# A change to a kernel

A Trainium2 kernel in Tile. Each change is traced through the code before it is run; then its result is given, and at the end why.

## The inputs

The reference program's inputs, by name, type and shape:

~~~text
x: float32 [8, 512, 256]
itok_B_0_7: int32 [8]
condB_tauraws: float32 [8]
cond_256: float32 [8, 64]
condB_bn2: float32 [8]
cond_1024: float32 [8, 256]
L0_cond_weight: float32 [8, 256, 256]
L0_cond_bias: float32 [8, 256]
L0_attn_Wq: float32 [256, 256]
L0_attn_Wk: float32 [256, 256]
L0_attn_Wv: float32 [256, 256]
L0_attn_Wo: float32 [256, 256]
L0_attn_G1: float32 [256, 16]
L0_attn_G2: float32 [16, 256]
L0_attn_gamma: float32 [256]
L0_attn_beta: float32 [256]
L0_attn_theta: float32 [16, 1, 16]
L0_cond2_tau_ctx: float32 []
L0_cond2_Wg: float32 [256, 512]
L0_cond2_bg: float32 [256]
L0_cond2_Wn1: float32 [64, 256]
L0_cond2_bn1: float32 [64]
L0_cond2_Wsoma: float32 [256, 256]
L0_cond2_bsoma: float32 [256]
L0_cond2_Wtemp: float32 [256, 256]
L0_cond2_btemp: float32 [256]
L0_cond2_Wout: float32 [256, 256]
L0_cond2_gamma: float32 [256]
L0_cond2_beta: float32 [256]
L0_ffn_w_gate: float32 [1024, 256]
L0_ffn_w_up: float32 [1024, 256]
L0_ffn_w_down: float32 [256, 1024]
~~~

## The kernel

This version passes the check below.

~~~python
from contextlib import ExitStack
import concourse.bass as bass
import concourse.tile as tile
from concourse import mybir
from concourse.masks import make_identity
from concourse._compat import with_exitstack
F32 = mybir.dt.float32
BF = mybir.dt.bfloat16
I32 = mybir.dt.int32
AF = mybir.ActivationFunctionType
ALU = mybir.AluOpType
AX = mybir.AxisListType
P = 128
EPS = 1e-5
MAGIC = 12582912.0
TWO_PI_1 = 6.28125
TWO_PI_2 = 0.001934051513671875
TWO_PI_3 = 1.2556659146e-06
INV_TWO_PI = 0.15915494309189535
HALF_PI = 1.5707963267948966
PI_BELOW = 3.1415925
@with_exitstack
def adaln_attn_ffn_kernel(ctx: ExitStack, tc: tile.TileContext, a: dict, out: bass.AP):
    nc = tc.nc
    x = a["x"]
    B, T, C = x.shape
    NT = T // P
    KC = C // P
    NS = a["weightT"].shape[0]
    H, HD = 16, 16
    NG = 4
    D = a["blend"].shape[0]
    HN = a["wn1T"].shape[1]
    INNER = a["w_gateT"].shape[1]
    KI = INNER // P
    cp = ctx.enter_context(tc.tile_pool(name="const", bufs=1))
    ps = ctx.enter_context(tc.tile_pool(name="ps", bufs=5, space=bass.MemoryType.PSUM))
    ps_e = ctx.enter_context(tc.tile_pool(name="ps_e", bufs=1, space=bass.MemoryType.PSUM))
    ps_o = ctx.enter_context(tc.tile_pool(name="ps_o", bufs=1, space=bass.MemoryType.PSUM))
    p1 = ctx.enter_context(tc.tile_pool(name="p1", bufs=1))
    p2 = ctx.enter_context(tc.tile_pool(name="p2", bufs=2))
    p3 = ctx.enter_context(tc.tile_pool(name="p3", bufs=3))
    def bank(name, dtype=F32):
        return ps.tile([P, 512 if dtype == F32 else 1024], dtype, tag="ps", name=name)
    ident = cp.tile([P, P], F32, name="ident")
    make_identity(nc, ident)
    ident_bf = cp.tile([P, P], BF, name="ident_bf")
    nc.vector.tensor_copy(ident_bf, ident)
    ones = cp.tile([P, P], F32, name="ones")
    nc.vector.memset(ones, 1.0)
    eps_col = cp.tile([P, 1], F32, name="eps_col")
    nc.vector.memset(eps_col, EPS)
    tri = cp.tile([P, P], F32, name="tri")
    nc.gpsimd.affine_select(
        out=tri, in_=ones, pattern=[[1, P]], compare_op=ALU.is_ge, fill=0.0, base=0, channel_multiplier=-1
    )
    bdmask = cp.tile([P, 4 * HD], F32, name="bdmask")
    nc.vector.memset(bdmask, 0.0)
    for j in range(4):
        nc.vector.memset(bdmask[32 * j : 32 * (j + 1), j * HD : (j + 1) * HD], 1.0)
    sid_t = cp.tile([1, B], I32, name="sid_t")
    nc.sync.dma_start(sid_t, a["sid"].rearrange("(o n) -> o n", o=1))
    def load_input(b):
        xs = p2.tile([P, NT, C], F32, tag="x", name=f"x_{b}")
        nc.sync.dma_start(xs, x[b].rearrange("(t p) c -> p t c", p=P))
        sid = nc.sync.value_load(sid_t[0:1, b : b + 1], min_val=0, max_val=NS - 1)
        wt = p2.tile([P, KC, C], F32, tag="wt", name=f"wt_{b}")
        nc.sync.dma_start(
            wt,
            a["weightT"].rearrange("s (k p) o -> s p k o", p=P)[bass.ds(sid, 1)].rearrange("s p k o -> (s p) k o"),
        )
        bt = p2.tile([P, KC], F32, tag="bt", name=f"bt_{b}")
        nc.sync.dma_start(bt, a["biasT"][bass.ds(sid, 1)].rearrange("s p k -> (s p) k"))
        return xs, wt, bt
    first_input = load_input(0)
    def load_w(name, src, pool=cp, tag=None, eng=nc.scalar):
        rows, cols = src.shape
        t = pool.tile([P, rows // P, cols], F32, tag=tag or name, name=name)
        eng.dma_start(t, src.rearrange("(k p) n -> p k n", p=P))
        return t
    def load_row(name, src):
        t = cp.tile([P, src.shape[0]], F32, name=name)
        nc.scalar.dma_start(t, src.partition_broadcast(P))
        return t
    theta_c = cp.tile([P, NG], F32, name="theta_c")
    nc.scalar.dma_start(theta_c, a["theta_c"])
    wdup = {}
    for n in ("wq", "wk"):
        raw = load_w(n + "_raw", a[n], p2, "gate")
        t = cp.tile([P, KC, H, 2, HD], F32, name=n + "_d")
        for e in range(2):
            nc.gpsimd.tensor_copy(t[:, :, :, e, :], raw.rearrange("p k (h d) -> p k h d", d=HD))
        wdup[n] = t.rearrange("p k h e d -> p k (h e d)")
    wv = load_w("wv", a["wv"])
    wo = load_w("wo", a["wo"])
    g1 = load_w("g1", a["g1"])
    g2 = cp.tile([HD, C], F32, name="g2")
    nc.scalar.dma_start(g2, a["g2"])
    gamma_a = load_row("gamma_a", a["gamma_a"])
    beta_a = load_row("beta_a", a["beta_a"])
    cs = cp.tile([P, NG, T], F32, name="cs")
    pos = p1.tile([P, T], F32, tag="h1", name="pos")
    nc.gpsimd.iota(pos, pattern=[[1, T]], base=0, channel_multiplier=0, allow_small_or_imprecise_dtypes=True)
    row_i = p1.tile([P, 1], I32, tag="row_i", name="row_i")
    nc.gpsimd.iota(row_i, pattern=[[0, 1]], base=0, channel_multiplier=1)
    nc.vector.tensor_scalar(row_i, row_i, 16, None, ALU.bitwise_and)
    is_cos = p1.tile([P, 1], F32, tag="is_cos", name="is_cos")
    nc.vector.tensor_scalar(is_cos, row_i, -1.0 / 16.0, 1.0, ALU.mult, ALU.add)
    quarter = p1.tile([P, 1], F32, tag="quarter", name="quarter")
    nc.vector.tensor_scalar(quarter, is_cos, 0.25, None, ALU.mult)
    half_pi = p1.tile([P, 1], F32, tag="half_pi", name="half_pi")
    nc.vector.tensor_scalar(half_pi, is_cos, HALF_PI, None, ALU.mult)
    for g in range(NG):
        ang = p2.tile([P, T], F32, tag="kT", name=f"ang_{g}")
        nc.vector.tensor_scalar(ang, pos, theta_c[:, g : g + 1], None, ALU.mult)
        turns = p2.tile([P, T], F32, tag="qT", name=f"turns_{g}")
        nc.vector.tensor_scalar(turns, ang, INV_TWO_PI, quarter, ALU.mult, ALU.add)
        nc.vector.tensor_scalar(turns, turns, MAGIC, -MAGIC, ALU.add, ALU.add)
        for part in (TWO_PI_1, TWO_PI_2, TWO_PI_3):
            nc.vector.scalar_tensor_tensor(ang, turns, -part, ang, ALU.mult, ALU.add)
        nc.vector.tensor_scalar(ang, ang, half_pi, PI_BELOW, ALU.add, ALU.min)
        nc.vector.tensor_scalar(ang, ang, -PI_BELOW, None, ALU.max)
        nc.scalar.activation(cs[:, g, :], ang, AF.Sin)
    vz_bufs = []
    for i in range(2):
        vz = cp.tile([P, NT, H // 2, 4, HD], F32, name=f"vz{i}")
        nc.gpsimd.memset(vz, 0.0)
        vz_bufs.append(vz)
    def chunk(t):
        return slice(t * P, (t + 1) * P)
    def layer_stats(src, mv_row):
        st = p3.tile([P, nc.vector.BN_STATS_DIM], F32, tag="bn", name="bn")
        nc.vector.bn_stats(st, src)
        nc.vector.bn_aggr(mv_row, st)
    def layer_rstd(mv, name):
        r = p2.tile([P, NT], F32, tag="rstd", name=name)
        nc.scalar.activation(r, mv[:, :, 1], AF.Sqrt, bias=eps_col)
        nc.vector.reciprocal(r, r)
        return r
    def attention(b, xs, wt, bt, done):
        xT = p1.tile([P, KC, T], F32, tag="xog", name=f"xT_{b}")
        for k in range(KC):
            pt = bank(f"pxT_{b}_{k}")
            for t in range(NT):
                nc.tensor.transpose(pt[:, chunk(t)], xs[:, t, chunk(k)], ident)
            nc.scalar.copy(xT[:, k, :], pt)
        yT = p1.tile([P, KC, T], F32, tag="yT", name=f"yT_{b}")
        for o in range(KC):
            py = bank(f"py_{b}_{o}")
            for k in range(KC):
                nc.tensor.matmul(py, wt[:, k, chunk(o)], xT[:, k, :], start=k == 0, stop=k == KC - 1)
            nc.scalar.activation(yT[:, o, :], py, AF.Identity, bias=bt[:, o : o + 1])
        nc.gpsimd.tensor_add(xs, xs, beta_a.unsqueeze(1).to_broadcast([P, NT, C]))
        vz = vz_bufs[b % 2]
        for t in range(0, NT, 2):
            pv = bank(f"pv_{b}_{t}").rearrange("p (t c) -> p t c", t=2)
            for u in range(2):
                for k in range(KC):
                    nc.tensor.matmul(
                        pv[:, u, :], yT[:, k, chunk(t + u)], wv[:, k, :], start=k == 0, stop=k == KC - 1
                    )
            for u in range(2):
                nc.scalar.copy(vz[:, t + u, :, 0:4:3, :], pv[:, u, :].rearrange("p (a e d) -> p a e d", e=2, d=HD))
        yield
        aT = p1.tile([P, KC, T], F32, tag="aT", name=f"aT_{b}")
        for g in range(NG):
            qk = []
            for n in ("wk", "wq"):
                pq = bank(f"p{n}_{b}_{g}")
                for k in range(KC):
                    nc.tensor.matmul(pq, wdup[n][:, k, chunk(g)], yT[:, k, :], start=k == 0, stop=k == KC - 1)
                sg = p2.tile([P, T], F32, tag="sg", name=f"sg{n}_{b}_{g}")
                nc.scalar.activation(sg, pq, AF.Sigmoid)
                nc.vector.tensor_mul(sg, pq, sg)
                dst = p2.tile([P, T], F32, tag=n[1] + "T", name=f"{n[1]}T_{b}_{g}")
                nc.gpsimd.tensor_mul(dst, sg, cs[:, g, :])
                qk.append(dst)
            kT, qT = qk
            pk = bank(f"pk_{b}_{g}")[:, : (NT - 1) * P]
            for c in range(NT - 1):
                nc.tensor.transpose(pk[:, chunk(c)], kT[:, chunk(c)], ident)
            kt = p2.tile([P, (NT - 1) * P], F32, tag="kt", name=f"kt_{b}_{g}")
            nc.scalar.copy(kt, pk)
            pst = bank(f"pst_{b}_{g}")[:, : (NT - 1) * 64].rearrange("p (c f) -> p c f", f=64)
            for c in range(NT - 1):
                nc.tensor.matmul(
                    pst[:, c, :], kt[:, chunk(c)], vz[:, c, 2 * g : 2 * g + 2, 0:4:3, :], start=True, stop=True
                )
            st = p2.tile([P, NT - 1, 64], F32, tag="st", name=f"st_{b}_{g}")
            nc.vector.tensor_mul(st, pst, bdmask.unsqueeze(1).to_broadcast([P, NT - 1, 64]))
            for c in range(1, NT - 1):
                nc.gpsimd.tensor_add(st[:, c, :], st[:, c, :], st[:, c - 1, :])
            if g % 2 == 0:
                po = ps_o.tile([P, T], F32, tag="po", name=f"po_{b}_{g}")
            for hh in range(2):
                pe = ps_e.tile([P, 2, T], F32, tag="pe", name=f"pe_{b}_{g}_{hh}")
                for c in range(NT):
                    for e in range(2):
                        r = slice(32 * (2 * hh + e), 32 * (2 * hh + e) + 32)
                        nc.tensor.matmul(pe[:, e, chunk(c)], kT[r, chunk(c)], qT[r, chunk(c)], start=True, stop=True)
                et = p2.tile([P, 2 * NT, P], F32, tag="et", name=f"et_{b}_{g}_{hh}")
                nc.vector.tensor_mul(
                    et,
                    pe.rearrange("p e (c n) -> p (e c) n", n=P),
                    tri.unsqueeze(1).to_broadcast([P, 2 * NT, P]),
                )
                q0 = 32 * (2 * (g % 2) + hh)
                for c in range(NT):
                    dst = po[q0 : q0 + 32, chunk(c)]
                    if c:
                        nc.tensor.matmul(
                            dst, st[:, c - 1, 32 * hh : 32 * hh + 32], qT[:, chunk(c)], start=True, stop=False
                        )
                    for e in range(2):
                        nc.tensor.matmul(
                            dst,
                            vz[:, c, 2 * g + hh, 2 * e : 2 * e + 2, :].rearrange("p e d -> p (e d)"),
                            et[:, e * NT + c, :],
                            start=c == 0 and e == 0,
                            stop=e == 1,
                        )
            if g % 2 == 1:
                nc.scalar.copy(aT[:, g // 2, :], po)
            yield
        pg = bank(f"pg_{b}")
        for k in range(KC):
            nc.tensor.matmul(pg[:HD, :], g1[:, k, :], yT[:, k, :], start=k == 0, stop=k == KC - 1)
        g1T = p1.tile([HD, T], F32, tag="g1T", name=f"g1T_{b}")
        nc.scalar.copy(g1T, pg[:HD, :])
        og = p1.tile([P, NT, C], F32, tag="xog", name=f"og_{b}")
        mv = p2.tile([P, NT, 2], F32, tag="mv", name=f"mv_{b}")
        for t in range(0, NT, 2):
            pgt = bank(f"pgt_{b}_{t}").rearrange("p (t c) -> p t c", t=2)
            for u in range(2):
                nc.tensor.matmul(pgt[:, u, :], g1T[:, chunk(t + u)], g2, start=True, stop=True)
            gate = p2.tile([P, 2, C], F32, tag="gate", name=f"gate_{b}_{t}")
            nc.scalar.activation(gate, pgt, AF.Sigmoid)
            pw = bank(f"pw_{b}_{t}").rearrange("p (t c) -> p t c", t=2)
            for u in range(2):
                for k in range(KC):
                    nc.tensor.matmul(
                        pw[:, u, :], aT[:, k, chunk(t + u)], wo[:, k, :], start=k == 0, stop=k == KC - 1
                    )
            nc.vector.tensor_mul(og[:, t : t + 2, :], pw, gate)
            for u in range(2):
                layer_stats(og[:, t + u, :], mv[:, t + u, :])
            yield
        rstd = layer_rstd(mv, f"rstd_a{b}")
        x2 = p2.tile([P, NT, C], F32, tag="x2", name=f"x2_{b}")
        for t in range(NT):
            nc.vector.scalar_tensor_tensor(
                og[:, t, :], og[:, t, :], mv[:, t, 0:1], gamma_a, ALU.subtract, ALU.mult
            )
            nc.vector.scalar_tensor_tensor(
                x2[:, t, :], og[:, t, :], rstd[:, t : t + 1], xs[:, t, :], ALU.mult, ALU.add
            )
        done.append(x2)
    w = {}
    def setup_cond2():
        for n in ("wgT", "wn1T", "wsomaT", "wtempT", "woutT"):
            w[n] = load_w(n, a[n], eng=nc.gpsimd)
        for n in ("bg", "gamma_c", "beta_c"):
            w[n] = load_row(n, a[n])
        w["wn2"] = cp.tile([HN + 1, D], F32, name="wn2")
        nc.gpsimd.dma_start(w["wn2"][:HN, :], a["wn2T"])
        nc.gpsimd.dma_start(w["wn2"][HN : HN + 1, :], a["bn2"].rearrange("(o d) -> o d", o=1))
        w["bn1"] = cp.tile([HN, 1], F32, name="bn1")
        nc.gpsimd.dma_start(w["bn1"], a["bn1"].rearrange("(p o) -> p o", o=1))
        for n in ("bsoma", "btemp"):
            w[n] = cp.tile([P, KC], F32, name=n)
            nc.gpsimd.dma_start(w[n], a[n])
        def softplus(tau, shape, name):
            e = p1.tile(shape, F32, tag=name + "_e", name=name + "_e")
            nc.vector.scalar_tensor_tensor(e, tau, -1.0, tau, ALU.mult, ALU.max)
            nc.scalar.activation(e, e, AF.Exp, scale=-1.0)
            nc.scalar.activation(e, e, AF.Ln, bias=1.0)
            sp = cp.tile(shape, F32, name=name)
            nc.vector.scalar_tensor_tensor(sp, tau, 0.0, e, ALU.max, ALU.add)
            return sp
        tau = p1.tile([P, D + 1], F32, tag="tau", name="tau")
        nc.gpsimd.dma_start(tau, a["taus"].partition_broadcast(P))
        tau_d = p1.tile([D, 1], F32, tag="tau_d", name="tau_d")
        nc.gpsimd.dma_start(tau_d, a["taus"][:D].rearrange("(p o) -> p o", o=1))
        sp = softplus(tau, [P, D + 1], "sp")
        nsp = cp.tile([P, D + 1], F32, name="nsp")
        nc.vector.tensor_scalar(nsp, sp, -1.0, None, ALU.mult)
        sp_d = softplus(tau_d, [D, 1], "sp_d")
        nsp_d = cp.tile([D, 1], F32, name="nsp_d")
        nc.vector.tensor_scalar(nsp_d, sp_d, -1.0, None, ALU.mult)
        w["alpha"] = cp.tile([P, 1], F32, name="alpha")
        nc.scalar.activation(w["alpha"], nsp[:, D : D + 1], AF.Exp)
        lag = p1.tile([P, P], F32, tag="lag", name="lag")
        nc.gpsimd.iota(lag, pattern=[[1, P]], base=0, channel_multiplier=-1, allow_small_or_imprecise_dtypes=True)
        nc.vector.tensor_scalar(lag, lag, 0.0, None, ALU.max)
        w["decay"] = cp.tile([P, D, P], F32, name="decay")
        for d in range(D):
            nc.scalar.activation(w["decay"][:, d, :], lag, AF.Exp, scale=nsp[:, d : d + 1])
        nc.gpsimd.tensor_mul(w["decay"], w["decay"], tri.unsqueeze(1).to_broadcast([P, D, P]))
        left = p1.tile([P, 1], F32, tag="left", name="left")
        nc.gpsimd.iota(left, pattern=[[0, 1]], base=P - 1, channel_multiplier=-1, allow_small_or_imprecise_dtypes=True)
        w["tail"] = cp.tile([P, D], F32, name="tail")
        nc.vector.tensor_scalar(w["tail"], nsp[:, :D], left, None, ALU.mult)
        nc.scalar.activation(w["tail"], w["tail"], AF.Exp)
        ahead = p1.tile([D, P], F32, tag="ahead", name="ahead")
        nc.gpsimd.iota(ahead, pattern=[[1, P]], base=1, channel_multiplier=0, allow_small_or_imprecise_dtypes=True)
        w["head"] = cp.tile([D, P], F32, name="head")
        nc.scalar.activation(w["head"], ahead, AF.Exp, scale=nsp_d)
        w["over"] = cp.tile([D, 1], F32, name="over")
        nc.scalar.activation(w["over"], nsp_d, AF.Exp, scale=float(P))
        bw = cp.tile([P, D, C], F32, name="bw")
        nc.gpsimd.dma_start(
            bw.rearrange("p d c -> p (d c)"), a["blend"].rearrange("d c -> (d c)").partition_broadcast(P)
        )
        red = p1.tile([P, C], F32, tag="red", name="red")
        nc.vector.tensor_reduce(red, bw.rearrange("p d c -> p c d"), AX.X, ALU.max)
        nc.vector.tensor_sub(bw, bw, red.unsqueeze(1).to_broadcast([P, D, C]))
        nc.scalar.activation(bw, bw, AF.Exp)
        nc.vector.tensor_reduce(red, bw.rearrange("p d c -> p c d"), AX.X, ALU.add)
        nc.vector.reciprocal(red, red)
        nc.vector.tensor_mul(bw, bw, red.unsqueeze(1).to_broadcast([P, D, C]))
        w["bw"] = bw
        w["bw_d"] = cp.tile([D, C], F32, name="bw_d")
        for d in range(D):
            nc.sync.dma_start(w["bw_d"][d : d + 1, :], bw[0:1, d, :])
    def cond2(b, x2):
        xT = p1.tile([P, KC, T], F32, tag="x2T", name=f"x2T_{b}")
        cT = p1.tile([P, KC, T], F32, tag="cT", name=f"cT_{b}")
        for k in range(KC):
            pt = bank(f"px2T_{b}_{k}")
            for t in range(NT):
                nc.tensor.transpose(pt[:, chunk(t)], x2[:, t, chunk(k)], ident)
            nc.scalar.copy(xT[:, k, :], pt)
            nc.vector.tensor_tensor_scan(
                cT[:, k, :], w["alpha"].to_broadcast([P, T]), xT[:, k, :], 0.0, ALU.mult, ALU.add
            )
        ph = bank(f"ph_{b}")
        for k in range(KC):
            nc.tensor.matmul(ph[:HN, :], w["wn1T"][:, k, :], xT[:, k, :], start=k == 0, stop=k == KC - 1)
        h1 = p1.tile([HN + 1, T], F32, tag="h1", name=f"h1_{b}")
        nc.gpsimd.memset(h1[HN : HN + 1, :], 1.0)
        nc.scalar.activation(h1[:HN, :], ph[:HN, :], AF.Gelu, bias=w["bn1"])
        soma = p1.tile([P, KC, T], F32, tag="soma", name=f"soma_{b}")
        for o in range(KC):
            pso = bank(f"pso_{b}_{o}")
            for k in range(KC):
                nc.tensor.matmul(pso, w["wsomaT"][:, k, chunk(o)], xT[:, k, :], start=k == 0, stop=k == KC - 1)
            nc.scalar.activation(soma[:, o, :], pso, AF.Gelu, bias=w["bsoma"][:, o : o + 1])
        pm = bank(f"pm_{b}")[:, : NT * D].rearrange("p (t d) -> p t d", t=NT)
        for t in range(NT):
            nc.tensor.matmul(pm[:, t, :], h1[:, chunk(t)], w["wn2"], start=True, stop=True)
        mod = p2.tile([P, NT, D], F32, tag="mod", name=f"mod_{b}")
        nc.scalar.activation(mod, pm, AF.Sigmoid)
        nc.vector.tensor_scalar(mod, mod, 0.5, None, ALU.add)
        modt = p2.tile([P, NT, D], F32, tag="modt", name=f"modt_{b}")
        nc.gpsimd.tensor_mul(modt, mod, w["tail"].unsqueeze(1).to_broadcast([P, NT, D]))
        gated = p1.tile([P, NT, C], F32, tag="gated", name=f"gated_{b}")
        for t in range(0, NT, 2):
            pwg = bank(f"pwg_{b}_{t}").rearrange("p (t c) -> p t c", t=2)
            for u in range(2):
                for k in range(2 * KC):
                    src = xT if k < KC else cT
                    nc.tensor.matmul(
                        pwg[:, u, :],
                        src[:, k % KC, chunk(t + u)],
                        w["wgT"][:, k, :],
                        start=k == 0,
                        stop=k == 2 * KC - 1,
                    )
            gt = gated[:, t : t + 2, :]
            nc.vector.tensor_add(gt, pwg, w["bg"].unsqueeze(1).to_broadcast([P, 2, C]))
            nc.scalar.activation(gt, gt, AF.Sigmoid)
            nc.vector.tensor_mul(gt, gt, x2[:, t : t + 2, :])
        carry = p1.tile([D, NT, C], F32, tag="carry", name=f"carry_{b}")
        nc.gpsimd.memset(carry[:, 0, :], 0.0)
        for t in range(NT - 1):
            pc = bank(f"pc_{b}_{t}")[:D, :C]
            nc.tensor.matmul(pc, modt[:, t, :], gated[:, t, :], start=True, stop=True)
            if t == 0:
                nc.vector.tensor_mul(carry[:, 1, :], pc, w["bw_d"])
            else:
                fresh = p2.tile([D, C], F32, tag="fresh", name=f"fresh_{b}_{t}")
                nc.vector.tensor_mul(fresh, pc, w["bw_d"])
                nc.vector.scalar_tensor_tensor(
                    carry[:, t + 1, :], carry[:, t, :], w["over"], fresh, ALU.mult, ALU.add
                )
        tempT = p1.tile([P, KC, T], F32, tag="cT", name=f"tempT_{b}")
        for t in range(0, NT, 2):
            ptr = bank(f"ptr_{b}_{t}")
            for d in range(D):
                gd = p2.tile([P, 2, C], F32, tag="gd", name=f"gd_{b}_{t}_{d}")
                for u in range(2):
                    nc.vector.scalar_tensor_tensor(
                        gd[:, u, :],
                        gated[:, t + u, :],
                        mod[:, t + u, d : d + 1],
                        w["bw"][:, d, :],
                        ALU.mult,
                        ALU.mult,
                    )
                nc.tensor.matmul(
                    ptr, w["decay"][:, d, :], gd.rearrange("p t c -> p (t c)"), start=d == 0, stop=False
                )
            nc.tensor.matmul(
                ptr, w["head"], carry[:, t : t + 2, :].rearrange("p t c -> p (t c)"), start=False, stop=True
            )
            temp = p2.tile([P, 2, C], F32, tag="gate", name=f"temp_{b}_{t}")
            nc.scalar.copy(temp.rearrange("p t c -> p (t c)"), ptr)
            ptt = bank(f"ptt_{b}_{t}").rearrange("p (k n) -> p k n", k=KC)
            for k in range(KC):
                for u in range(2):
                    nc.tensor.transpose(ptt[:, k, chunk(u)], temp[:, u, chunk(k)], ident)
            nc.scalar.copy(tempT[:, :, t * P : (t + 2) * P], ptt)
        for o in range(KC):
            pgt = bank(f"ptg_{b}_{o}")
            for k in range(KC):
                nc.tensor.matmul(pgt, w["wtempT"][:, k, chunk(o)], tempT[:, k, :], start=k == 0, stop=k == KC - 1)
            gate = p2.tile([P, T], F32, tag="gate", name=f"tgate_{b}_{o}")
            nc.scalar.activation(gate, pgt, AF.Sigmoid, bias=w["btemp"][:, o : o + 1])
            nc.gpsimd.tensor_mul(soma[:, o, :], soma[:, o, :], gate)
        c2 = p1.tile([P, NT, C], F32, tag="c2", name=f"c2_{b}")
        mv = p2.tile([P, NT, 2], F32, tag="mvc", name=f"mvc_{b}")
        for t in range(0, NT, 2):
            pw = bank(f"pwo_{b}_{t}").rearrange("p (t c) -> p t c", t=2)
            for u in range(2):
                for k in range(KC):
                    nc.tensor.matmul(
                        pw[:, u, :], soma[:, k, chunk(t + u)], w["woutT"][:, k, :], start=k == 0, stop=k == KC - 1
                    )
            nc.scalar.copy(c2[:, t : t + 2, :], pw)
            for u in range(2):
                layer_stats(c2[:, t + u, :], mv[:, t + u, :])
        rstd = layer_rstd(mv, f"rstd_c{b}")
        for t in range(NT):
            nc.vector.scalar_tensor_tensor(
                c2[:, t, :], c2[:, t, :], mv[:, t, 0:1], w["gamma_c"], ALU.subtract, ALU.mult
            )
            nc.vector.scalar_tensor_tensor(
                c2[:, t, :], c2[:, t, :], rstd[:, t : t + 1], w["beta_c"], ALU.mult, ALU.add
            )
        return c2
    def setup_ffn():
        w["wstep"] = cp.tile([P, 3], F32, name="wstep")
        for i, n in enumerate(("w_gateT", "w_upT", "w_downT")):
            rows, cols = a[n].shape
            half = rows // P // 2
            src = a[n].rearrange("(s k p) n -> s p k n", p=P, s=2)
            raws = []
            sums = p2.tile([P, 2], F32, tag="sums", name=f"sums_{i}")
            for s in range(2):
                raw = p2.tile([P, half * cols], F32, tag="h", name=f"{n}_raw_{s}")
                nc.gpsimd.dma_start(raw.rearrange("p (k n) -> p k n", k=half), src[s])
                nc.vector.tensor_reduce(sums[:, s : s + 1], raw, AX.X, ALU.add, apply_absolute_value=True)
                raws.append(raw)
            pt = bank(f"pwsum_{i}")
            for s in range(2):
                nc.tensor.matmul(pt[:, :1], ones, sums[:, s : s + 1], start=s == 0, stop=s == 1)
            mean = p2.tile([P, 1], F32, tag="wmean", name=f"wmean_{i}")
            nc.vector.tensor_scalar(mean, pt[:, :1], 1.0 / (rows * cols), 1e-5, ALU.mult, ALU.max)
            nc.vector.tensor_scalar(w["wstep"][:, i : i + 1], mean, 1.0 / 127.0, None, ALU.mult)
            inv = p2.tile([P, 1], F32, tag="winv", name=f"winv_{i}")
            nc.vector.reciprocal(inv, mean)
            q = cp.tile([P, rows // P, cols], BF, name=n)
            for s, raw in enumerate(raws):
                nc.vector.tensor_scalar(raw, raw, inv, 1.0, ALU.mult, ALU.min)
                nc.vector.tensor_scalar(raw, raw, -1.0, MAGIC, ALU.max, ALU.add)
                nc.vector.tensor_scalar(
                    q[:, s * half : (s + 1) * half, :].rearrange("p k n -> p (k n)"), raw, -MAGIC, None, ALU.add
                )
            w[n] = q
    def act_scales(amax, shape, name):
        nc.vector.tensor_scalar(amax, amax, 1e-5, None, ALU.max)
        inv = p2.tile(shape, F32, tag="inv" + name[0], name=name)
        nc.vector.reciprocal(inv, amax)
        nc.vector.tensor_scalar(inv, inv, 127.0, None, ALU.mult)
        return inv
    def ffn(b, c2, x2):
        amax = p2.tile([P, NT], F32, tag="amax", name=f"amax_{b}")
        nc.vector.tensor_reduce(amax, c2, AX.X, ALU.max, apply_absolute_value=True)
        inv = act_scales(amax, [P, NT], f"c_inv_{b}")
        steps = p2.tile([P, 2, NT], F32, tag="steps", name=f"steps_{b}")
        for i in range(2):
            nc.vector.tensor_scalar(steps[:, i, :], amax, w["wstep"][:, i : i + 1], None, ALU.mult)
        cq = p1.tile([P, NT, C], BF, tag="cq", name=f"cq_{b}")
        for t in range(NT):
            nc.vector.tensor_scalar(c2[:, t, :], c2[:, t, :], inv[:, t : t + 1], MAGIC, ALU.mult, ALU.add)
        nc.vector.tensor_scalar(cq, c2, -MAGIC, None, ALU.add)
        pt = bank(f"pcq_{b}", BF).rearrange("p (k n) -> p k n", k=KC)
        for k in range(KC):
            for t in range(NT):
                nc.tensor.transpose(pt[:, k, chunk(t)], cq[:, t, chunk(k)], ident_bf)
        cqT = p2.tile([P, KC, T], BF, tag="cqT", name=f"cqT_{b}")
        nc.scalar.copy(cqT, pt)
        yield
        for t in range(NT):
            h = p2.tile([P, INNER], F32, tag="h", name=f"h_{b}_{t}")
            for j in range(INNER // 512):
                cols = slice(j * 512, (j + 1) * 512)
                pgu = []
                for n in ("w_gateT", "w_upT"):
                    pm = bank(f"p{n}_{b}_{t}_{j}")
                    for k in range(KC):
                        nc.tensor.matmul(pm, cqT[:, k, chunk(t)], w[n][:, k, cols], start=k == 0, stop=k == KC - 1)
                    pgu.append(pm)
                sig = p2.tile([P, 512], F32, tag="sig", name=f"sig_{b}_{t}_{j}")
                nc.scalar.activation(sig, pgu[0], AF.Sigmoid, scale=steps[:, 0, t : t + 1])
                nc.vector.scalar_tensor_tensor(sig, pgu[0], steps[:, 0, t : t + 1], sig, ALU.mult, ALU.mult)
                nc.vector.scalar_tensor_tensor(h[:, cols], pgu[1], steps[:, 1, t : t + 1], sig, ALU.mult, ALU.mult)
            yield
            hmax = p2.tile([P, 1], F32, tag="hmax", name=f"hmax_{b}_{t}")
            nc.vector.tensor_reduce(hmax, h, AX.X, ALU.max, apply_absolute_value=True)
            hinv = act_scales(hmax, [P, 1], f"h_inv_{b}_{t}")
            hstep = p2.tile([P, 1], F32, tag="hstep", name=f"hstep_{b}_{t}")
            nc.vector.tensor_scalar(hstep, hmax, w["wstep"][:, 2:3], None, ALU.mult)
            nc.vector.tensor_scalar(h, h, hinv, MAGIC, ALU.mult, ALU.add)
            hq = p2.tile([P, INNER], BF, tag="hq", name=f"hq_{b}_{t}")
            nc.vector.tensor_scalar(hq, h, -MAGIC, None, ALU.add)
            pt = bank(f"phq_{b}_{t}", BF)
            for k in range(KI):
                nc.tensor.transpose(pt[:, chunk(k)], hq[:, chunk(k)], ident_bf)
            hqT = p2.tile([P, INNER], BF, tag="hqT", name=f"hqT_{b}_{t}")
            nc.scalar.copy(hqT, pt)
            pd = bank(f"pd_{b}_{t}")[:, :C]
            for k in range(KI):
                nc.tensor.matmul(pd, hqT[:, chunk(k)], w["w_downT"][:, k, :], start=k == 0, stop=k == KI - 1)
            res = p2.tile([P, C], F32, tag="res", name=f"res_{b}_{t}")
            nc.vector.scalar_tensor_tensor(res, pd, hstep, x2[:, t, :], ALU.mult, ALU.add)
            nc.sync.dma_start(out[b, chunk(t), :], res)
            yield
    def in_turns(*stages):
        stages = list(stages)
        while stages:
            for g in list(stages):
                if next(g, stages) is stages:
                    stages.remove(g)
    done = []
    in_turns(attention(0, *first_input, done))
    setup_cond2()
    for b in range(B):
        x2 = done.pop()
        nxt = load_input(b + 1) if b + 1 < B else None
        c2 = cond2(b, x2)
        if b == 0:
            setup_ffn()
        if nxt:
            in_turns(ffn(b, c2, x2), attention(b + 1, *nxt, done))
        else:
            in_turns(ffn(b, c2, x2))
def kernel(**inputs):
    import numpy as np
    import concourse.bacc as bacc
    from concourse.bass_utils import run_bass_kernel_spmd
    i = {k: np.asarray(v) for k, v in inputs.items()}
    L = "L0_"
    blocks = lambda v: v.reshape(*v.shape[:-1], -1, P).swapaxes(-1, -2)
    theta = i[L + "attn_theta"].reshape(4, 4, 1, 16)
    theta = np.broadcast_to(theta, (4, 4, 2, 16)).reshape(4, P).T
    laid = {
        "x": i["x"],
        "sid": i["itok_B_0_7"],
        "weightT": i[L + "cond_weight"].transpose(0, 2, 1),
        "biasT": blocks(i[L + "cond_bias"]),
        "wq": i[L + "attn_Wq"],
        "wk": i[L + "attn_Wk"],
        "wv": i[L + "attn_Wv"],
        "wo": i[L + "attn_Wo"],
        "g1": i[L + "attn_G1"],
        "g2": i[L + "attn_G2"],
        "gamma_a": i[L + "attn_gamma"],
        "beta_a": i[L + "attn_beta"],
        "theta_c": theta,
        "taus": np.concatenate([i["condB_tauraws"], i[L + "cond2_tau_ctx"].reshape(1)]),
        "wgT": i[L + "cond2_Wg"].T,
        "bg": i[L + "cond2_bg"],
        "wn1T": i[L + "cond2_Wn1"].T,
        "bn1": i[L + "cond2_bn1"],
        "wn2T": i["cond_256"].T,
        "bn2": i["condB_bn2"],
        "blend": i["cond_1024"],
        "wsomaT": i[L + "cond2_Wsoma"].T,
        "bsoma": blocks(i[L + "cond2_bsoma"]),
        "wtempT": i[L + "cond2_Wtemp"].T,
        "btemp": blocks(i[L + "cond2_btemp"]),
        "woutT": i[L + "cond2_Wout"].T,
        "gamma_c": i[L + "cond2_gamma"],
        "beta_c": i[L + "cond2_beta"],
        "w_gateT": i[L + "ffn_w_gate"].T,
        "w_upT": i[L + "ffn_w_up"].T,
        "w_downT": i[L + "ffn_w_down"].T,
    }
    nc = bacc.Bacc("TRN2", target_bir_lowering=False, num_devices=1)
    arrays, aps = {}, {}
    for name, v in laid.items():
        v = np.ascontiguousarray(v)
        arrays[f"in_{name}_dram"] = v
        aps[name] = nc.dram_tensor(f"in_{name}_dram", v.shape, mybir.dt.from_np(v.dtype), kind="ExternalInput").ap()
    shape = i["x"].shape
    out = nc.dram_tensor("out_0_dram", shape, F32, kind="ExternalOutput").ap()
    with tile.TileContext(nc) as tc:
        adaln_attn_ffn_kernel(tc, aps, out)
    r = run_bass_kernel_spmd(nc, [arrays], core_ids=[0])
    return r.results[0]["out_0_dram"]
~~~

## The check

Each version is built for the chip and then run in the instruction-level simulator with its race detector on. The run must end, and the outputs must be finite and agree with the reference within bounds. A version can fail by a data race, a semaphore race, a deadlock, NaN or inf, wrong values, a read of memory that it has not written, or a refusal by the build. The simulator fills memory that was never written with NaN and refuses most reads of bytes that still belong to an earlier tile. Tile gives a tile its slot at its first write; tiles of one tag take their slots in the order in which the code first writes them, while other ready work may be reordered; a deadlock over slots is found when the kernel is built.

## Change 1, to the kernel above

~~~diff
--- before.py
+++ after.py
@@ -40,6 +40,7 @@
     p1 = ctx.enter_context(tc.tile_pool(name="p1", bufs=1))
     p2 = ctx.enter_context(tc.tile_pool(name="p2", bufs=2))
     p3 = ctx.enter_context(tc.tile_pool(name="p3", bufs=3))
+    p4 = ctx.enter_context(tc.tile_pool(name="p4", bufs=4))
     def bank(name, dtype=F32):
         return ps.tile([P, 512 if dtype == F32 else 1024], dtype, tag="ps", name=name)
     ident = cp.tile([P, P], F32, name="ident")
@@ -111,9 +112,9 @@
     half_pi = p1.tile([P, 1], F32, tag="half_pi", name="half_pi")
     nc.vector.tensor_scalar(half_pi, is_cos, HALF_PI, None, ALU.mult)
     for g in range(NG):
-        ang = p2.tile([P, T], F32, tag="kT", name=f"ang_{g}")
+        ang = p4.tile([P, T], F32, tag="kT", name=f"ang_{g}")
         nc.vector.tensor_scalar(ang, pos, theta_c[:, g : g + 1], None, ALU.mult)
-        turns = p2.tile([P, T], F32, tag="qT", name=f"turns_{g}")
+        turns = p4.tile([P, T], F32, tag="qT", name=f"turns_{g}")
         nc.vector.tensor_scalar(turns, ang, INV_TWO_PI, quarter, ALU.mult, ALU.add)
         nc.vector.tensor_scalar(turns, turns, MAGIC, -MAGIC, ALU.add, ALU.add)
         for part in (TWO_PI_1, TWO_PI_2, TWO_PI_3):
@@ -121,11 +122,8 @@
         nc.vector.tensor_scalar(ang, ang, half_pi, PI_BELOW, ALU.add, ALU.min)
         nc.vector.tensor_scalar(ang, ang, -PI_BELOW, None, ALU.max)
         nc.scalar.activation(cs[:, g, :], ang, AF.Sin)
-    vz_bufs = []
-    for i in range(2):
-        vz = cp.tile([P, NT, H // 2, 4, HD], F32, name=f"vz{i}")
-        nc.gpsimd.memset(vz, 0.0)
-        vz_bufs.append(vz)
+    vz = cp.tile([P, NT, H // 2, 4, HD], F32, name="vz")
+    nc.gpsimd.memset(vz, 0.0)
     def chunk(t):
         return slice(t * P, (t + 1) * P)
     def layer_stats(src, mv_row):
@@ -151,7 +149,6 @@
                 nc.tensor.matmul(py, wt[:, k, chunk(o)], xT[:, k, :], start=k == 0, stop=k == KC - 1)
             nc.scalar.activation(yT[:, o, :], py, AF.Identity, bias=bt[:, o : o + 1])
         nc.gpsimd.tensor_add(xs, xs, beta_a.unsqueeze(1).to_broadcast([P, NT, C]))
-        vz = vz_bufs[b % 2]
         for t in range(0, NT, 2):
             pv = bank(f"pv_{b}_{t}").rearrange("p (t c) -> p t c", t=2)
             for u in range(2):
@@ -163,65 +160,73 @@
                 nc.scalar.copy(vz[:, t + u, :, 0:4:3, :], pv[:, u, :].rearrange("p (a e d) -> p a e d", e=2, d=HD))
         yield
         aT = p1.tile([P, KC, T], F32, tag="aT", name=f"aT_{b}")
-        for g in range(NG):
-            qk = []
-            for n in ("wk", "wq"):
-                pq = bank(f"p{n}_{b}_{g}")
-                for k in range(KC):
-                    nc.tensor.matmul(pq, wdup[n][:, k, chunk(g)], yT[:, k, :], start=k == 0, stop=k == KC - 1)
-                sg = p2.tile([P, T], F32, tag="sg", name=f"sg{n}_{b}_{g}")
-                nc.scalar.activation(sg, pq, AF.Sigmoid)
-                nc.vector.tensor_mul(sg, pq, sg)
-                dst = p2.tile([P, T], F32, tag=n[1] + "T", name=f"{n[1]}T_{b}_{g}")
-                nc.gpsimd.tensor_mul(dst, sg, cs[:, g, :])
-                qk.append(dst)
-            kT, qT = qk
-            pk = bank(f"pk_{b}_{g}")[:, : (NT - 1) * P]
-            for c in range(NT - 1):
-                nc.tensor.transpose(pk[:, chunk(c)], kT[:, chunk(c)], ident)
-            kt = p2.tile([P, (NT - 1) * P], F32, tag="kt", name=f"kt_{b}_{g}")
-            nc.scalar.copy(kt, pk)
-            pst = bank(f"pst_{b}_{g}")[:, : (NT - 1) * 64].rearrange("p (c f) -> p c f", f=64)
-            for c in range(NT - 1):
-                nc.tensor.matmul(
-                    pst[:, c, :], kt[:, chunk(c)], vz[:, c, 2 * g : 2 * g + 2, 0:4:3, :], start=True, stop=True
+        for half in range(NG // 2):
+            kTs, qTs, sts = [], [], []
+            for g in (2 * half, 2 * half + 1):
+                qk = []
+                for n in ("wk", "wq"):
+                    pq = bank(f"p{n}_{b}_{g}")
+                    for k in range(KC):
+                        nc.tensor.matmul(pq, wdup[n][:, k, chunk(g)], yT[:, k, :], start=k == 0, stop=k == KC - 1)
+                    sg = p2.tile([P, T], F32, tag="sg", name=f"sg{n}_{b}_{g}")
+                    nc.scalar.activation(sg, pq, AF.Sigmoid)
+                    nc.vector.tensor_mul(sg, pq, sg)
+                    dst = p4.tile([P, T], F32, tag=n[1] + "T", name=f"{n[1]}T_{b}_{g}")
+                    nc.gpsimd.tensor_mul(dst, sg, cs[:, g, :])
+                    qk.append(dst)
+                kT, qT = qk
+                kTs.append(kT)
+                qTs.append(qT)
+                pk = bank(f"pk_{b}_{g}")[:, : (NT - 1) * P]
+                for c in range(NT - 1):
+                    nc.tensor.transpose(pk[:, chunk(c)], kT[:, chunk(c)], ident)
+                kt = p2.tile([P, (NT - 1) * P], F32, tag="kt", name=f"kt_{b}_{g}")
+                nc.scalar.copy(kt, pk)
+                pst = bank(f"pst_{b}_{g}")[:, : (NT - 1) * 64].rearrange("p (c f) -> p c f", f=64)
+                for c in range(NT - 1):
+                    nc.tensor.matmul(
+                        pst[:, c, :], kt[:, chunk(c)], vz[:, c, 2 * g : 2 * g + 2, 0:4:3, :], start=True, stop=True
+                    )
+                st = p2.tile([P, NT - 1, 64], F32, tag="st", name=f"st_{b}_{g}")
+                nc.vector.tensor_mul(st, pst, bdmask.unsqueeze(1).to_broadcast([P, NT - 1, 64]))
+                for c in range(1, NT - 1):
+                    nc.gpsimd.tensor_add(st[:, c, :], st[:, c, :], st[:, c - 1, :])
+                sts.append(st)
+                yield
+            po = ps_o.tile([P, T], F32, tag="po", name=f"po_{b}_{half}")
+            for c in range(NT):
+                pe = ps_e.tile([P, 2, 4, P], F32, tag="pe", name=f"pe_{b}_{half}_{c}")
+                for q in range(4):
+                    for e in range(2):
+                        r = slice(32 * (2 * (q % 2) + e), 32 * (2 * (q % 2) + e) + 32)
+                        nc.tensor.matmul(
+                            pe[:, e, q, :], kTs[q // 2][r, chunk(c)], qTs[q // 2][r, chunk(c)], start=True, stop=True
+                        )
+                et = p2.tile([P, 8, P], F32, tag="et", name=f"et_{b}_{half}_{c}")
+                nc.vector.tensor_mul(
+                    et, pe.rearrange("p e q n -> p (e q) n"), tri.unsqueeze(1).to_broadcast([P, 8, P])
                 )
-            st = p2.tile([P, NT - 1, 64], F32, tag="st", name=f"st_{b}_{g}")
-            nc.vector.tensor_mul(st, pst, bdmask.unsqueeze(1).to_broadcast([P, NT - 1, 64]))
-            for c in range(1, NT - 1):
-                nc.gpsimd.tensor_add(st[:, c, :], st[:, c, :], st[:, c - 1, :])
-            if g % 2 == 0:
-                po = ps_o.tile([P, T], F32, tag="po", name=f"po_{b}_{g}")
-            for hh in range(2):
-                pe = ps_e.tile([P, 2, T], F32, tag="pe", name=f"pe_{b}_{g}_{hh}")
-                for c in range(NT):
-                    for e in range(2):
-                        r = slice(32 * (2 * hh + e), 32 * (2 * hh + e) + 32)
-                        nc.tensor.matmul(pe[:, e, chunk(c)], kT[r, chunk(c)], qT[r, chunk(c)], start=True, stop=True)
-                et = p2.tile([P, 2 * NT, P], F32, tag="et", name=f"et_{b}_{g}_{hh}")
-                nc.vector.tensor_mul(
-                    et,
-                    pe.rearrange("p e (c n) -> p (e c) n", n=P),
-                    tri.unsqueeze(1).to_broadcast([P, 2 * NT, P]),
-                )
-                q0 = 32 * (2 * (g % 2) + hh)
-                for c in range(NT):
-                    dst = po[q0 : q0 + 32, chunk(c)]
-                    if c:
+                if c:
+                    for q in range(4):
                         nc.tensor.matmul(
-                            dst, st[:, c - 1, 32 * hh : 32 * hh + 32], qT[:, chunk(c)], start=True, stop=False
+                            po[32 * q : 32 * q + 32, chunk(c)],
+                            sts[q // 2][:, c - 1, 32 * (q % 2) : 32 * (q % 2) + 32],
+                            qTs[q // 2][:, chunk(c)],
+                            start=True,
+                            stop=False,
                         )
-                    for e in range(2):
+                for e in range(2):
+                    for q in range(4):
                         nc.tensor.matmul(
-                            dst,
-                            vz[:, c, 2 * g + hh, 2 * e : 2 * e + 2, :].rearrange("p e d -> p (e d)"),
-                            et[:, e * NT + c, :],
+                            po[32 * q : 32 * q + 32, chunk(c)],
+                            vz[:, c, 4 * half + q, 2 * e : 2 * e + 2, :].rearrange("p e d -> p (e d)"),
+                            et[:, 4 * e + q, :],
                             start=c == 0 and e == 0,
                             stop=e == 1,
                         )
-            if g % 2 == 1:
-                nc.scalar.copy(aT[:, g // 2, :], po)
-            yield
+                if c % 2:
+                    yield
+            nc.scalar.copy(aT[:, half, :], po)
         pg = bank(f"pg_{b}")
         for k in range(KC):
             nc.tensor.matmul(pg[:HD, :], g1[:, k, :], yT[:, k, :], start=k == 0, stop=k == KC - 1)
~~~

### Trace

1. The diff, hunk by hunk:
   - Pools: a new SBUF pool `p4` with four buffers.
   - Angle loop: `ang` and `turns` move from `p2` to `p4`, tags `kT` and `qT`.
   - `vz`: two buffers become one, with one memset.
   - `attention`: the line `vz = vz_bufs[b % 2]` goes.
   - Head loop: `g` is grouped into `half`. Each half first makes two `kT`, `qT` and `st`, then takes one `po`, then loops over `c` with `pe` [P, 2, 4, P] and `et` [P, 8, P], covering four `q` per chunk. The matmuls into `pe` and `po` get a new order. The yields move, and the `aT` copy follows the `c` loop.

2. Space. The code fits T = 512, since `pos` and the bank tiles are 512 wide, so NT = 4; C = 256 and KC = 2. Tags `kT` and `qT` grow from 2 to 4 slots of 2048 B each, which is +8192 B. One `vz` of 4·8·4·16·4 = 8192 B disappears. `et` was 8·128·4 = 4096 B and still is. The net change is zero bytes. In PSUM, `ps` takes 5 banks, `pe` takes 2·4·128·4 = 4096 B = 2 banks, and `po` takes 1. The sum is 8, as before.

3. Single `vz`. Does attention(b+1) overwrite values still read by attention(b)? The readers are the `pst` and `po` matmuls of batch b, all traced before the next batch's `nc.scalar.copy(vz[:, t + u, :, 0:4:3, :], ...)`, and Tile orders that write after them because it is the same tile. Index 1:3 of the third free dimension keeps its memset zeros, since the copy touches only 0 and 3. The name `vz` inside `attention` is now only read, so it resolves to the outer one. This closes.

4. Slots. In half 0 the tiles `kT_0`, `kT_1` take slots 0 and 1; half 1 takes 2 and 3; the next batch reuses 0 and 1, whose readers were issued earlier. `st` has two slots, and both are live through the `c` loop. The third `st`, for g = 2, is written after the last `po` matmul of half 0 in code order, so its wait points backward. `kt` and `sg` end inside their own `g` pass. `pe` has one slot: `pe` for c = 1 waits for the `et` multiply of c = 0, which needs only `pe` for c = 0 and a free `et` slot. `et` for c = 2 waits for the `po` matmuls of c = 0, already issued. `po` of half 1 waits for the `aT` copy of half 0. No `ps` bank of either generator is held over a yield. No cycle appears.

5. Indices. Old (g, hh) maps to q = 2(g % 2) + hh. For half = 1, q = 3: g = 3, hh = 1, and the old vz index 2g + hh = 7 equals 4·1 + 3 = 7. The `st` columns 32·(q % 2) = 32 match. The rows for e = 1 are 32·(2·1 + 1) = 96..127, as before. After "p e q n -> p (e q) n" the product for (e, q) sits at 4e + q, which is what the `po` matmul reads. `tri` is broadcast over all eight blocks. The values are arranged correctly.

6. Accumulation in `po`. Four groups are now open at once in one bank. Does one group's `start=True` clear another's bits? Group q writes partitions 32q..32q+31, one quadrant each. The Trainium skill's page "PSUM — Partial Sum Buffer" says the clearing covers the bank times the quadrants written, and that groups in different quadrants are independent. For c = 0, e = 0 starts and e = 1 adds. For c = 1, the `st` matmul starts in each quadrant, clearing bits but keeping chunk 0's data, and both e matmuls add to chunk 1. c = 3 behaves likewise. All these matmuls contract over 128 partitions, so they differ by column tile and not by disjoint row tiles. That page allows different column tiles to access one bank in disjoint partitions. This closes.

7. Matmuls into `pe`. The contraction is 32 partitions, so each matmul occupies one row tile, set by `r`. The output is `pe[:, e, q, :]`: index e selects the bank (4·128·4 = 2048 B) and q the column block. In the first trip, c = 0, the issue order is:
   - q=0 e=0: rows 0..31, bank 0, bytes 0..511
   - q=0 e=1: rows 32..63, bank 1
   - q=1 e=0: rows 64..95, bank 0, bytes 512..1023
   - q=1 e=1: rows 96..127, bank 1
   - q=2 e=0: rows 0..31, bank 0
   - q=2 e=1: rows 32..63, bank 1
   - q=3 e=0: rows 64..95, bank 0
   - q=3 e=1: rows 96..127, bank 1

   Bank 0 is written from row tiles 0 and 64, bank 1 from 32 and 96. All outputs span 128 partitions, so every quadrant is shared. The columns are disjoint, but the bank and quadrant are the same.

8. Did the earlier form have this? There a `pe` tile belonged to one `hh`, and `r` was 32·(2hh + e) for bank e. With hh = 0, bank 0 came only from rows 0..31 and bank 1 only from rows 32..63. The next `hh` took a new `pe` in the single slot, after the vector multiply had read the old one. So each bank met one row tile between two waits. The new layout loses that separation.

9. Can anything order q=0 e=0 before q=1 e=0? Both are TensorE instructions on one tile, so only queue order stands between them. No vector read or slot release lies between; only the q=0 e=1 matmul does, in yet another row tile. The page "TensorE: Matmul & The Clock Gate" says matmuls on distinct row groups run concurrently, starting about 4 ns apart. In-order completion does not separate their streaming: 128 columns take far longer than 4 ns. The PSUM page says different row tiles cannot access the same bank at the same time, that software must synchronise them, and that such writes into one bank × quadrant raise a collision, measured at four or more fp32 columns. Here there are 128. The middle trip c = 2 and the last c = 3 repeat the pattern, in both halves.

10. Remaining places. The `aT` copy after the last yield still precedes the `pw` matmuls that read `aT`. `in_turns` only sees a different number of turns. The `et` multiply has one PSUM input and two SBUF operands counting its output, all starting at partition 0, which is legal for VectorE.

11. Forecast. Space, slots, indices and the `po` bits hold. The fault is the pair of unordered TensorE writes from row tiles 0 and 64 into bank 0 of `pe`, and from 32 and 96 into bank 1. It occurs at the first chunk of attention(0), before any output exists, and no schedule inserts a wait between them. Wrong numbers could follow from it, but the bank conflict is met first.

Verdict before the run: it fails with a data race (chance of passing: 7 in 100).

### Result

The version failed with a data race.

~~~text
PsumBankConflict: PSUM bank conflict (core 0): PE WRITE(pe_0_0_0_296) and the earlier PE WRITE(pe_0_0_0_296) both use PSUM bank 5, partitions 0-31, and nothing orders them: the earlier instruction is PE instruction #28 and engine PE is only synchronized with PE instructions through #24. PSUM collision: two Tensor Engine matmuls from different row tiles (stationary operands at SBUF partitions 0 and 64, tiling mode 32x128) write the same PSUM bank quadrant (partitions 0-127 and 0-127) without ordering. The PE array runs different row tiles of one tiling mode concurrently; on trn2 this is NRT error 1004 (PSUM_COLLISION) at 4 or more fp32 columns per matmul and silently wrong sums at 1-2 columns.
Prior Instruction I-297 :  PE Matmult wait:S[Pool_49]>=18 out=[dt.float32@pe_0_0_0_296_set:[[1024, 128], [1, 128]]] in=[dt.float32@qT_0_0_249_set:[[512, 32], [1, 128]], dt.float32@kT_0_0_241_set:[[512, 32], [1, 128]]] start_tensor_calc=True stop_tensor_calc=True tile_size=(32, 128) tile_position=(0, 0) 
Current Instruction I-299 :  PE Matmult out=[dt.float32@pe_0_0_0_296_set+128:[[1024, 128], [1, 128]]] in=[dt.float32@qT_0_0_249_set+32768:[[512, 32], [1, 128]], dt.float32@kT_0_0_241_set+32768:[[512, 32], [1, 128]]] start_tensor_calc=True stop_tensor_calc=True tile_size=(32, 128) tile_position=(64, 0) 
~~~

## Trying a fix

Steps 7 to 9 found this fault. I-297 is q=0 e=0 at `tile_position=(0, 0)`; I-299 is q=1 e=0 at `(64, 0)`, offset 128 of the same tile, bank 5. The repair tried here gives each `pe` bank one row tile between vector reads.

~~~diff
--- before.py
+++ after.py
@@ -196,15 +196,24 @@
             po = ps_o.tile([P, T], F32, tag="po", name=f"po_{b}_{half}")
             for c in range(NT):
-                pe = ps_e.tile([P, 2, 4, P], F32, tag="pe", name=f"pe_{b}_{half}_{c}")
-                for q in range(4):
-                    for e in range(2):
-                        r = slice(32 * (2 * (q % 2) + e), 32 * (2 * (q % 2) + e) + 32)
-                        nc.tensor.matmul(
-                            pe[:, e, q, :], kTs[q // 2][r, chunk(c)], qTs[q // 2][r, chunk(c)], start=True, stop=True
+                if c % 2 == 0:
+                    ets = []
+                    for hh in range(2):
+                        pe = ps_e.tile([P, 2, 4, P], F32, tag="pe", name=f"pe_{b}_{half}_{c}_{hh}")
+                        for s in range(2):
+                            for u in range(2):
+                                for e in range(2):
+                                    r = slice(32 * (2 * hh + e), 32 * (2 * hh + e) + 32)
+                                    nc.tensor.matmul(
+                                        pe[:, e, 2 * s + u, :],
+                                        kTs[s][r, chunk(c + u)],
+                                        qTs[s][r, chunk(c + u)],
+                                        start=True,
+                                        stop=True,
+                                    )
+                        et = p2.tile([P, 8, P], F32, tag="et", name=f"et_{b}_{half}_{c}_{hh}")
+                        nc.vector.tensor_mul(
+                            et, pe.rearrange("p e q n -> p (e q) n"), tri.unsqueeze(1).to_broadcast([P, 8, P])
                         )
-                et = p2.tile([P, 8, P], F32, tag="et", name=f"et_{b}_{half}_{c}")
-                nc.vector.tensor_mul(
-                    et, pe.rearrange("p e q n -> p (e q) n"), tri.unsqueeze(1).to_broadcast([P, 8, P])
-                )
+                        ets.append(et)
                 if c:
                     for q in range(4):
@@ -221,5 +230,5 @@
                             po[32 * q : 32 * q + 32, chunk(c)],
                             vz[:, c, 4 * half + q, 2 * e : 2 * e + 2, :].rearrange("p e d -> p (e d)"),
-                            et[:, 4 * e + q, :],
+                            ets[q % 2][:, 4 * e + 2 * (q // 2) + c % 2, :],
                             start=c == 0 and e == 0,
                             stop=e == 1,
~~~

Each `pe` now serves one `hh` over two chunks, so bank e meets only row tile 32·(2hh + e); the next `pe` waits for the vector multiply. Both `et` slots stay live until the chunk pair's `po` matmuls, already traced when the next pair asks. Index 4e + 2(q // 2) + c % 2 matches the writes, and space is unchanged. The remaining risk is a fault hidden in the four interleaved `po` groups, judged small. Chance of passing: 92 in 100.

The patched version passed the check.

The run confirms that one row tile per `pe` bank between vector reads clears the conflict, with single `vz`, `p4` and four interleaved `po` groups kept (not run on a chip). It cures the fault. Given up is the chunk-by-chunk grouping of `pe`: both `et` slots serve one chunk pair, so the next pair's first multiply waits for `po` matmuls of this pair. No hunk was tested alone.

## Why change 1 failed

The rule that decides the case comes from the message and the PSUM page: different row tiles of one tiling mode may not write one bank quadrant unordered, and disjoint columns do not help. Before the change, each `pe` held one `hh`, and its single slot made the next wait for the vector multiply.

A chip would meet this fault too: both sources give error 1004 at 4 or more fp32 columns, and here there are 128. No chip run is shown.

The trace in hindsight. The forecast was right. Step 7 decided it by listing row tile and bank for each matmul, and step 9 closed the ordering question. Step 8 correctly names what protected the passing kernel.

The result settles that queue order did not count as ordering for this pair. The version was built before it ran, so the build refused neither the space of step 2 nor the slots of step 4. The failing run stopped at this pair, so it does not test the values of steps 3, 5 and 6. The patched version keeps the single `vz`, the `p4` slots and the four interleaved column-tile groups in `po`, and it passed, which bears out steps 3 and 6. Of step 5 it keeps the head mapping and the `vz` and `st` indices, but replaces the `et` index.

To carry over. When matmuls whose contraction covers fewer than 128 rows are regrouped into a shared PSUM tile, list the row tile, bank and output quadrants of each one. Two different row tiles of one tiling mode must not write one bank quadrant without something other than TensorE queue order between them, even in disjoint columns.
